# A change to a kernel

A Trainium2 kernel in Tile for eight cores. Each change is traced through the code before it is run; then its result is given, and at the end why.

## The inputs

From the reference program:

~~~python
kernel_name = 'mk_seq_postln_d1_jaxref_r4_3f31a7'
_drawn_inputs = setup_float32
def setup_float32(seed: int=0):
    np.random.seed(seed)
    _w = jnp.asarray
    def _L0_attn_setup():
        import math
        import jax, jax.numpy as jnp
        import numpy as np
        NUM_HEADS = 32
        HIDDEN = 1024
        HEAD_DIM = HIDDEN // NUM_HEADS
        NEG_INF = -1e+30
        def _alibi_slopes(n: int) -> jnp.ndarray:
            cp2 = 2 ** math.floor(math.log2(n))
            base = 2.0 ** (-2.0 ** (-(math.log2(cp2) - 3)))
            slopes = base ** np.arange(1, cp2 + 1, dtype=np.float64)
            if cp2 != n:
                extra_base = 2.0 ** (-2.0 ** (-(math.log2(2 * cp2) - 3)))
                rem = min(cp2, n - cp2)
                extra = extra_base ** np.arange(1, 1 + 2 * rem, 2, dtype=np.float64)
                slopes = np.concatenate([slopes, extra])
            return jnp.asarray(slopes, dtype=jnp.float32)
        key = jax.random.key(0)
        k1, k2, k3 = jax.random.split(key, 3)
        B, S = (2, 512)
        hidden_states = jax.random.normal(k1, (B, S, HIDDEN), dtype=jnp.float32)
        Wqkv = jax.random.normal(k2, (HIDDEN, NUM_HEADS * HEAD_DIM + 2 * HEAD_DIM), dtype=jnp.float32) * 0.02
        Wo = jax.random.normal(k3, (HIDDEN, HIDDEN), dtype=jnp.float32) * 0.02
        return {'hidden_states': hidden_states, 'Wqkv': Wqkv, 'Wo': Wo}
    _L0_attn_in = _L0_attn_setup()
    def _L0_ffn_setup():
        import jax, jax.numpy as jnp
        import numpy as np
        GROUP_SIZE = 128
        QMAX = 7.0
        QMIN = -8.0
        def quantize_dequantize(w):
            out_f, in_f = w.shape
            wg = w.reshape(out_f, in_f // GROUP_SIZE, GROUP_SIZE)
            absmax = jnp.max(jnp.abs(wg), axis=-1, keepdims=True)
            scale = absmax / QMAX
            safe_scale = jnp.where(scale > 0, scale, 1.0)
            q = jnp.clip(jnp.round(wg / safe_scale), QMIN, QMAX)
            wq = q * scale
            return wq.reshape(out_f, in_f)
        key = jax.random.key(0)
        k1, k2, k3 = jax.random.split(key, 3)
        B, S, D_IN, D_OUT = (4, 512, 1024, 1024)
        x = jax.random.normal(k1, (B, S, D_IN), dtype=jnp.float32)
        weight = jax.random.normal(k2, (D_OUT, D_IN), dtype=jnp.float32) * 0.02
        bias = jax.random.normal(k3, (D_OUT,), dtype=jnp.float32) * 0.02
        return {'x': x, 'weight': weight, 'bias': bias}
    _L0_ffn_in = _L0_ffn_setup()
    _d = {'L0_attn_hidden_states': _L0_attn_in['hidden_states'], 'L0_attn_Wqkv': _L0_attn_in['Wqkv'], 'L0_attn_Wo': _L0_attn_in['Wo'], 'L0_ffn_weight': _L0_ffn_in['weight'], 'L0_ffn_bias': _L0_ffn_in['bias']}
    _x0 = _d['L0_attn_hidden_states']
    _d['L0_attn_hidden_states'] = jax.random.normal(jax.random.fold_in(jax.random.key(0), 1), (4, 1024, 1024), dtype=_x0.dtype)
    del _x0
    return _d
def setup_float32(seed=0):
    import zlib
    import numpy as np
    out = dict(_drawn_inputs(seed))
    spreads = {}
    factors = {'L0_ffn_bias': 3.407}
    for name, (base, spread) in spreads.items():
        noise = np.random.default_rng([zlib.crc32(name.encode()), seed]).standard_normal(out[name].shape)
        drawn = base * np.exp(spread * noise) if base else spread * noise
        out[name] = jnp.asarray(drawn.astype(out[name].dtype))
    for name, factor in factors.items():
        out[name] = (out[name] * factor).astype(out[name].dtype)
    return out
def setup_inputs():
    return {k: jnp.asarray(v).astype(jnp.bfloat16) for k, v in setup_float32(0).items()}
~~~

## The kernel

This version passes the check below. Parts that the changes do not touch are left out, as marked.

~~~python
import math
import ml_dtypes
import numpy as np
import concourse.bass as bass
from concourse import mybir
from concourse.libnrt import PhysicalAddress, get_dma_mask_from_physical, logical_to_physical_core_id
AF = mybir.ActivationFunctionType
ALU = mybir.AluOpType
AX = mybir.AxisListType
ET = mybir.EngineType
BF = mybir.dt.bfloat16
F32 = mybir.dt.float32
I32 = mybir.dt.int32
H = 1024
NHEAD = 32
D = 32
EPS = 1e-5
MAGIC = 12582912.0
ARRIVAL = (0, 1, 3, 5, 4, 7, 2, 6)
NAUG = 3
# ... lines 21 to 23 left out
    base = 2.0 ** (-(2.0 ** (-(math.log2(NHEAD) - 3))))
# ... lines 25 to 27 left out
    for _ in range(n):
# ... lines 29 to 49 left out
    am = np.zeros((4, 5, NAUG, 512), bf)
# ... lines 51 to 54 left out
        am[r, 0, g], am[r, 1, g] = hi, lo
# ... lines 56 to 75 left out
def _exact(tc, ins, out, dist_d, id_d):
    nc = tc.nc
    x, wqkv, wo = ins["L0_attn_hidden_states"], ins["L0_attn_Wqkv"], ins["L0_attn_Wo"]
    wf, bias = ins["L0_ffn_weight"], ins["L0_ffn_bias"]
# ... lines 80 to 85 left out
    ):
        ident = wp.tile([128, 128], BF, name="x_id")
        nc.sync.dma_start(out=ident[:], in_=id_d[:, :])
        wq = wp.tile([128, 8, H + 64], BF, name="x_wq")
        nc.sync.dma_start(out=wq[:], in_=wqkv[:, :].rearrange("(t p) n -> p t n", p=128))
        wos = wp.tile([128, 8, H], BF, name="x_wo")
        nc.sync.dma_start(out=wos[:], in_=wo[:, :].rearrange("(t p) n -> p t n", p=128))
        bb = wp.tile([128, H], BF, name="x_bb")
# ... lines 94 to 98 left out
        epst = wp.tile([128, 1], F32, name="x_eps")
        nc.vector.memset(epst[:], EPS)
        wall = wp.tile([128, 8, H], BF, name="x_wall")
        wk4 = wp.tile([128, 8, 4, 32], BF, name="x_wk4")
        nc.vector.tensor_copy(wk4[:], wq[:, :, None, H:H + 32].broadcast_to([128, 8, 4, 32]))
        def transpose8(dst, src):
            tp = pg.tile([128, 8, 128], BF, name="x_tp", tag="g")
# ... lines 106 to 124 left out
        xT = wp.tile([128, 8, H], BF, name="x_xT")
# ... lines 126 to 128 left out
        def norm(r):
            bs = wk.tile([128, 2, 6], F32, name="x_bs")
            for hh in range(2):
                nc.vector.bn_stats(bs[:, hh, :], r[:, 512 * hh:512 * hh + 512])
            ag = wk.tile([128, 2], F32, name="x_ag")
# ... lines 134 to 138 left out
        with tc.For_i(0, 4, 1) as b:
# ... lines 140 to 153 left out
            with tc.For_i(0, 1024, 128) as q0:
# ... lines 155 to 167 left out
                at = wk.tile([128, H], BF, name="x_at")
                for h in range(NHEAD):
                    g, r = divmod(h, 4)
                    sl = slice(32 * r, 32 * r + 32)
                    sp = ps.tile([128, 2, 512], F32, name="x_s")
# ... lines 173 to 189 left out
                aT = wk.tile([128, 8, 128], BF, name="x_aT")
                transpose8(aT[:], at)
                r = wk.tile([128, H], F32, name="x_r")
                for hh in range(2):
                    rp = pg.tile([128, 512], F32, name="x_rp", tag="g")
# ... lines 195 to 201 left out
                for hh in range(2):
                    up = pg.tile([128, 512], F32, name="x_up", tag="g")
# ... lines 204 to 211 left out
def kernel(tc, ins, outs):
# ... lines 213 to 228 left out
    pid = nc.sync.partition_id()
# ... lines 230 to 235 left out
    ):
# ... lines 237 to 239 left out
        wq = wp.tile([128, 8, H], BF, name="wq")
        wos = wp.tile([128, 8, H], BF, name="wos")
        ident = wp.tile([128, 128], BF, name="ident")
        ptab = wp.tile([128, 256], BF, name="ptab")
        am = wp.tile([128, NAUG, 512], BF, name="am")
        eh = wp.tile([128, 8, NHEAD - 4 * NAUG], F32, name="eh")
        vh = wp.tile([128, 8, NHEAD - 4 * NAUG, 33], BF, name="vh")
        sel = wp.tile([128, 8], F32, name="sel")
        wsh = wk.tile([128, 8, 128], BF, name="wsh", tag="rq")
        bb = wp.tile([128, H], BF, name="bb")
# ... lines 250 to 262 left out
        ones = wp.tile([128, 1], BF, name="ones")
        nc.vector.memset(ones[:], 1.0 / H)
        epst = wp.tile([128, 1], F32, name="epst")
# ... lines 266 to 278 left out
        rcs = wp.tile([128, 4, NHEAD], F32, name="rcs")
# ... lines 280 to 286 left out
        vv = wp.tile([128, 8, 32], BF, name="vv")
        krv = wk.tile([128, 8, 64], BF, name="krv", tag="rT")
        wall = wp.tile([128, 8, 8, 128], BF, name="wall")
        every = [wp.tile([128, 8, H], BF, name=f"every{j}") for j in range(4)]
        fin = xo
        xT = wp.tile([128, 8, 512], BF, name="xT")
        kt = wp.tile([128, 8, 128], BF, name="kt")
        va = wp.tile([128, 8, 33], BF, name="va")
        qt = [wp.tile([128, 512], BF, name=f"qt{g}") for g in range(8)]
        NP = 3
        pt = [wp.tile([128, 4, H], BF, name=f"pt{i}") for i in range(NP)]
# ... lines 298 to 300 left out
        with tc.collective(replica_groups=[list(range(8))], shared_outs=[krv[:], vv[:], wall[:], flags[:]] + [e[:] for e in every], sems=22) as cc, tc.manual_schedule(engines={ET.PE, ET.DVE, ET.Activation}):
            k_sem, w_sem, v_sem = cc.sems[0], cc.sems[1], cc.sems[6]
# ... lines 303 to 320 left out
            for j in range(4):
                tp = psg.tile([128, 8, 128], BF, name="tp", tag="gen")
# ... lines 323 to 344 left out
            for arm in tc.SwitchCoreId([ET.Pool], n=128):
                dst = PhysicalAddress.from_phys(logical_to_physical_core_id(arm.logical ^ 1))
                mask = get_dma_mask_from_physical(arm.pa.phys, dst.phys)
                n = bin(get_dma_mask_from_physical(dst.phys, arm.pa.phys)).count("1")
                cc.remote_dma(krv[:], kto[:], remote_sem=k_sem, pid=dst.pnc, routing_id=dst.rid, dma_engine_mask=mask)
                cc.remote_dma(vv[64:128], vv[0:64], remote_sem=v_sem, pid=dst.pnc, routing_id=dst.rid, dma_engine_mask=mask)
                cc.wait_inc(k_sem, n, acquire=[krv[:]])
                cc.wait_inc(v_sem, n, acquire=[vv[64:128]])
# ... lines 353 to 361 left out
            def qproj(g, c0, c1):
                st = {}
                def piece(t0, t1):
                    if t0 == 0:
                        st["qp"] = psg.tile([128, c1 - c0], F32, name="qp", tag="gen")
                    for t in range(t0, t1):
                        nc.tensor.matmul(st["qp"][:], wq[:, t, 128 * g:128 * g + 128], xT[:, t, c0:c1], start=(t == 0), stop=(t == 7))
                    if t1 == 8:
                        nc.vector.tensor_copy(qt[g][:, c0:c1], st["qp"][:])
                return lambda: piece(0, 4), lambda: piece(4, 8)
            def vheads(g):
                h0 = 4 * (g - NAUG)
                nc.gpsimd.tensor_tensor(out=vh[:, :, h0:h0 + 4, :], in0=va[:, :, None, :].broadcast_to([128, 8, 4, 33]), in1=eh[:, :, h0:h0 + 4, None].broadcast_to([128, 8, 4, 33]), op=ALU.mult)
            def wprep():
# ... lines 376 to 381 left out
                wc = wk.tile([128, 8, 128], BF, name="wc", tag="aT")
                wT = wk.tile([128, H], BF, name="wT", tag="rT")
                nc.vector.tensor_reduce(out=amx[:], in_=wsh[:], axis=AX.X, op=ALU.max, apply_absolute_value=True)
                nc.vector.tensor_scalar(out=scl[:], in0=amx[:], scalar1=1.0 / 7.0, scalar2=None, op0=ALU.mult)
                nc.vector.tensor_scalar(out=saf[:], in0=scl[:], scalar1=0.0, scalar2=None, op0=ALU.is_le)
                nc.vector.tensor_tensor(out=saf[:], in0=saf[:], in1=scl[:], op=ALU.add)
                nc.vector.reciprocal(saf[:], saf[:])
                def scales():
                    nc.gpsimd.tensor_tensor(out=wf32[:], in0=wsh[:], in1=saf[:, :, None].broadcast_to([128, 8, 128]), op=ALU.mult)
                def rounds():
                    nc.vector.tensor_scalar(out=wf32[:], in0=wf32[:], scalar1=MAGIC, scalar2=MAGIC, op0=ALU.add, op1=ALU.subtract)
                def clips():
                    nc.vector.tensor_scalar(out=wf32[:], in0=wf32[:], scalar1=7.0, scalar2=-8.0, op0=ALU.min, op1=ALU.max)
                    nc.gpsimd.tensor_tensor(out=wf32[:], in0=wf32[:], in1=scl[:, :, None].broadcast_to([128, 8, 128]), op=ALU.mult)
                    nc.gpsimd.tensor_tensor(out=idw[:], in0=ident[:, None, :].broadcast_to([128, 8, 128]), in1=sel[:, :, None].broadcast_to([128, 8, 128]), op=ALU.mult)
                def sums(h):
                    nc.vector.tensor_reduce(out=ws[:, h:h + 1], in_=wf32[:, 4 * h:4 * h + 4, :], axis=AX.XY, op=ALU.add)
                    if h:
                        nc.vector.tensor_scalar(out=ws[:, 0:1], in0=ws[:, 0:1], scalar1=ws[:, 1:2], scalar2=1.0, op0=ALU.add, op1=ALU.add)
                        nc.vector.tensor_scalar(out=ws[:, 0:1], in0=ws[:, 0:1], scalar1=-1.0 / H, scalar2=None, op0=ALU.mult)
                def centre(h):
                    sl = slice(4 * h, 4 * h + 4)
                    nc.vector.scalar_tensor_tensor(out=wc[:, sl, :], in0=wf32[:, sl, :], scalar=ws[:, 0:1], in1=idw[:, sl, :], op0=ALU.add, op1=ALU.add)
                def share():
                    wtp = psg.tile([128, 8, 128], BF, name="wtp", tag="gen")
                    for t in range(8):
                        nc.tensor.transpose(wtp[:, t, :], wc[:, t, :], ident[:])
                    nc.vector.tensor_copy(wT[:], wtp[:].rearrange("p a b -> p (a b)"))
                    inc = cc.remote_dma_broadcast_einops(wall[:].rearrange("p r i o -> p r (i o)"), wT[:], remote_sem=w_sem, repeat="R p f -> S p R f")
                    cc.wait_inc(w_sem, inc, acquire=[wall[:]])
                return scales, rounds, clips, lambda: sums(0), lambda: sums(1), lambda: centre(0), lambda: centre(1), share
            npt = [0]
            def attention(j, g, at):
                P = pt[npt[0] % NP]
                npt[0] += 1
                blocks = [(2 * j + 1, 64, 64)] + [(kb, 0, 128) for kb in range(2 * j, -1, -1)]
                units, cur, width = [], [], 0
                for b in blocks:
                    if width + b[2] > 512:
                        units.append(cur)
                        cur, width = [], 0
                    cur.append(b)
                    width += b[2]
                units.append(cur)
                def scores(u, col):
                    n = sum(b[2] for b in u)
                    sp = [pss.tile([128, 2, 512], F32, name="sp", tag="s") for _ in range(2)]
                    o = 0
                    for bi, (kb, c0, w) in enumerate(u):
                        c = 128 * j + c0
                        for r in range(4):
                            nc.tensor.matmul(sp[r // 2][:, r % 2, o:o + w], kt[32 * r:32 * r + 32, kb, :], qt[g][32 * r:32 * r + 32, c:c + w], start=(bi == 0), stop=(g >= NAUG), skip_group_check=True)
                        if g < NAUG:
                            for r in range(4):
                                nc.tensor.matmul(sp[r // 2][:, r % 2, o:o + w], ptab[32 * r:32 * r + 5, 128:256], am[32 * r:32 * r + 5, g, c - 64 * kb:c - 64 * kb + w], start=False, stop=True, skip_group_check=True)
                        o += w
                    for a in range(2):
                        nc.scalar.activation(P[:, 2 * a:2 * a + 2, col:col + n], sp[a][:, :, 0:n], AF.Exp)
                nb = len(blocks)
# ... lines 441 to 448 stand in the diff
                            mv = va[:, kb, :] if g < NAUG else vh[:, kb, 4 * (g - NAUG) + r, :]
                            nc.tensor.matmul(pv[:, r, :], P[:, r, 128 * bi:128 * bi + 128], mv, start=(r == 0 and bi == 0), stop=(bi == nb - 1), skip_group_check=True)
                    if b1 == nb:
# ... lines 452 to 457 stand in the diff
                for u in units:
                    steps.append((lambda u=u, col=col: scores(u, col), mask if b0 == 0 else None, lambda b0=b0, b1=b0 + len(u): pvs(b0, b1)))
# ... lines 460 to 499 stand in the diff
                    tp = psg.tile([128, 8, 128], BF, name="atp", tag="gen")
                    for t in range(8):
                        nc.tensor.transpose(tp[:, t, :], at[:, t, :], ident[:])
                    st["aT"] = wk.tile([128, 8, 128], BF, name="aT")
                    nc.vector.tensor_copy(st["aT"][:], tp[:])
                    st["rT"] = wk.tile([128, 8, 128], BF, name="rT")
                    st["rq"] = wk.tile([128, 8, 128], BF, name="rq")
                def wo_b(ho):
                    if ho % 4 == 0:
                        st["rp"] = psg.tile([128, 4, 128], F32, name="rp", tag="gen")
                    rp = st["rp"]
                    for t in range(8):
                        nc.tensor.matmul(rp[:, ho % 4, :], wos[:, t, 128 * ho:128 * ho + 128], st["aT"][:, t, :], start=(t == 0), stop=(t == 7), skip_group_check=True)
                    if ho % 4 == 3:
                        sl = slice(ho - 3, ho + 1)
# ... lines 515 to 531 stand in the diff
                        rstd = wk.tile([128, 1], F32, name="rstd")
                        rsqrt(rstd[:], v[:, 1:2])
                        e.tensor_tensor(out=v[:, 2:3], in0=v[:, 1:2], in1=rstd[:], op=ALU.mult)
                    e.tensor_scalar(out=v[:, 3:4], in0=v[:, 0:1], scalar1=-EPS, scalar2=EPS * EPS, op0=ALU.mult, op1=ALU.add)
                    st["v"] = v
                    st["u"] = wk.tile([128, 2, 512], F32, name="u")
                    st["bs"] = wk.tile([128, 2, 6], F32, name="bs")
# ... lines 539 to 545 stand in the diff
                    if q % 4 == 3:
                        nc.vector.scalar_tensor_tensor(out=st["u"][:, hh, :], in0=bb[:, 512 * hh:512 * hh + 512], scalar=st["v"][:, 2:3], in1=up[:], op0=ALU.mult, op1=ALU.add)
                        later.append(lambda: nc.vector.bn_stats(st["bs"][:, hh, :], st["u"][:, hh, :]))
                def ln():
# ... lines 550 to 557 stand in the diff
                        e.tensor_tensor(out=w[:, 0:1], in0=ag[:, 1:2], in1=st["v"][:, 3:4], op=ALU.add)
                        rsqrt(w[:, 1:2], w[:, 0:1])
                    e.tensor_scalar(out=w[:, 2:3], in0=ag[:, 0:1], scalar1=-1.0, scalar2=w[:, 1:2], op0=ALU.mult, op1=ALU.mult)
                    st["w"] = w
                def norm():
# ... lines 563 to 595 stand in the diff
                e.tensor_scalar(out=c[:, 2, :], in0=f, scalar1=1e34, scalar2=None, op0=ALU.is_le)
                e.tensor_tensor(out=c[:, 0, :], in0=c[:, 0, :], in1=c[:, 1, :], op=ALU.mult)
                cb = wk.tile([128, 128], BF, name="cb", bufs=1)
                e.tensor_tensor(out=cb[:], in0=c[:, 0, :], in1=c[:, 2, :], op=ALU.mult)
                return cb
            def gather(cb):
                cp = psg.tile([128, 1], F32, name="cp", tag="gen")
                nc.tensor.matmul(cp[:], cb[:], one[:], start=True, stop=True)
                nc.scalar.activation(mine[:, 0:1], cp[:], AF.Identity, bias=c128[:, 0:1], scale=-1.0)
                inc = cc.remote_dma_broadcast_einops(flags[:], mine[:], remote_sem=cc.sems[14], repeat="R p f -> S p R f")
                cc.wait_inc(cc.sems[14], inc, acquire=[flags[:]])
            def verdict():
                fs = wk.tile([128, 1], BF, name="fs", bufs=1)
                with nc.allow_low_precision("counts"):
                    nc.vector.tensor_reduce(out=fs[:], in_=flags[:], axis=AX.XY, op=ALU.max)
                fp = psg.tile([1, 1], F32, name="fp", tag="gen")
                nc.tensor.matmul(fp[:], fs[:], one[:], start=True, stop=True)
# ... lines 613 to 707 stand in the diff
            fill[2] += [lambda: vheads(4)]
            fill[5] += [lambda: vheads(5)]
            fill[7] += [lambda: vheads(6)]
            fill[9] += [lambda: vheads(7)]
            after = dict(zip((1, 4, 5, 8, 9, 10, 11, 14), wprep_))
            def back(v):
                if n[0] == 0:
                    v[1]()
                if pend and pend[0][1] is not None:
                    pend[0][1]()
                slot()
                v[2]()
                while later:
                    later.pop(0)()
                n[0] += 1
                if n[0] in after:
                    after[n[0]]()
                if v[3] is not None:
                    v[3]()
            def queue(fs):
                for q, f in enumerate(fs):
                    if q < len(fill):
# ... lines 730 to 736 stand in the diff
                    s_()
                    if (j, g, si) == (3, 0, 1):
                        for f in qproj(0, 0, 384):
                            f()
                    if (j, g, si) == (3, 0, 0):
# ... lines 742 to 784 stand in the diff
~~~

## The check

Each version is built for the chip and then run in the instruction-level simulator with its race detector on. The run must end, and the outputs must be finite and agree with the reference within bounds. A version can fail by a data race, a semaphore race, a deadlock, NaN or inf, wrong values, a read of memory that it has not written, or a refusal by the build. The simulator fills memory that was never written with NaN and refuses most reads of bytes that still belong to an earlier tile. Tile gives a tile its slot at its first write; tiles of one tag take their slots in the order in which the code first writes them, while other ready work may be reordered; a deadlock over slots is found when the kernel is built.

## Change 1, to the kernel above

~~~diff
--- before.py
+++ after.py
@@ -441,8 +441,8 @@
                 st = {}
                 def pvs(b0, b1):
                     if b0 == 0:
-                        st["pv"] = psg.tile([128, 4, 33], F32, name="pv", tag="gen")
-                    pv = st["pv"]
+                        st["t"] = psg.tile([128, 272], F32, name="pv", tag="gen")
+                    pv = st["t"][:, 0:132].rearrange("p (r d) -> p r d", r=4)
                     for r in range(4):
                         for bi in range(b0, b1):
                             kb = blocks[bi][0]
@@ -452,6 +452,8 @@
                         rc = rcs[:, j, 4 * g:4 * g + 4].rearrange("p (r o) -> p r o", o=1)
                         nc.vector.reciprocal(rc, pv[:, :, 32:33])
                         nc.vector.tensor_tensor(out=at[:, g, :].rearrange("p (r d) -> p r d", r=4), in0=pv[:, :, 0:32], in1=rc.broadcast_to([128, 4, 32]), op=ALU.mult)
+                        while hooks:
+                            hooks.pop(0)(st["t"][:, 264:266])
                 def mask():
                     nc.vector.tensor_tensor(out=P[:, :, 64:192], in0=P[:, :, 64:192], in1=ptab[:, None, 0:128].broadcast_to([128, 4, 128]), op=ALU.mult)
                 steps, col, b0 = [], 64, 0
@@ -460,40 +462,71 @@
                     col += sum(b[2] for b in u)
                     b0 += len(u)
                 return steps, P
-            def attention0(p, at):
+            def attention20(g, at):
                 P = pt[npt[0] % NP]
                 npt[0] += 1
-                blocks = [(1, 64, 64), (0, 0, 128)]
-                Pv = P[:].rearrange("p h (s c) -> p h s c", c=512)
-                def scores():
+                if g < NP:
+                    nc.gpsimd.memset(P[:, :, 256:320], 0.0)
+                Pv = P[:].rearrange("p h (s c) -> p h s c", c=256)
+                st = {}
+                def pieces(blocks):
                     sp = [pss.tile([128, 2, 512], F32, name="sp", tag="s") for _ in range(2)]
-                    for k in range(2):
-                        g, o = 2 * p + k, 192 * k
-                        for kb, c, w in blocks:
+                    o = 0
+                    for j, kb, c0, w in blocks:
+                        c = 128 * j + c0
+                        for r in range(4):
+                            nc.tensor.matmul(sp[r // 2][:, r % 2, o:o + w], kt[32 * r:32 * r + 32, kb, :], qt[g][32 * r:32 * r + 32, c:c + w], start=(o == 0), stop=(g >= NAUG), skip_group_check=True)
+                        if g < NAUG:
                             for r in range(4):
-                                nc.tensor.matmul(sp[r // 2][:, r % 2, o:o + w], kt[32 * r:32 * r + 32, kb, :], qt[g][32 * r:32 * r + 32, c:c + w], start=(o == 0), stop=(g >= NAUG), skip_group_check=True)
-                            if g < NAUG:
-                                for r in range(4):
-                                    nc.tensor.matmul(sp[r // 2][:, r % 2, o:o + w], ptab[32 * r:32 * r + 5, 128:256], am[32 * r:32 * r + 5, g, c - 64 * kb:c - 64 * kb + w], start=False, stop=True, skip_group_check=True)
-                            o += w
+                                nc.tensor.matmul(sp[r // 2][:, r % 2, o:o + w], ptab[32 * r:32 * r + 5, 128:256], am[32 * r:32 * r + 5, g, c - 64 * kb:c - 64 * kb + w], start=False, stop=True, skip_group_check=True)
+                        o += w
+                    return sp
+                def scores1():
+                    sp = pieces([(0, 1, 64, 64), (0, 0, 0, 128), (2, 5, 64, 64), (2, 4, 0, 128)])
                     for a in range(2):
-                        nc.scalar.activation(Pv[:, 2 * a:2 * a + 2, :, 64:256], sp[a][:, :, 0:384].rearrange("p h (s c) -> p h s c", c=192), AF.Exp)
+                        nc.scalar.activation(Pv[:, 2 * a:2 * a + 2, 0:2, 64:256], sp[a][:, :, 0:384].rearrange("p h (s c) -> p h s c", c=192), AF.Exp)
+                def scores2():
+                    sp = pieces([(2, kb, 0, 128) for kb in (3, 2, 1, 0)])
+                    for a in range(2):
+                        nc.scalar.activation(P[:, 2 * a:2 * a + 2, 512:1024], sp[a][:], AF.Exp)
                 def mask():
-                    for k in range(2):
-                        (nc.vector if p == 1 else nc.gpsimd).tensor_tensor(out=Pv[:, :, k, 64:192], in0=Pv[:, :, k, 64:192], in1=ptab[:, None, 0:128].broadcast_to([128, 4, 128]), op=ALU.mult)
-                def pvs():
-                    pv = psg.tile([128, 8, 33], F32, name="pv0", tag="gen")
-                    for k in range(2):
-                        g = 2 * p + k
+                    nc.vector.tensor_tensor(out=Pv[:, :, 0:2, 64:192], in0=Pv[:, :, 0:2, 64:192], in1=ptab[:, None, None, 0:128].broadcast_to([128, 4, 2, 128]), op=ALU.mult)
+                def pvs(bs):
+                    if bs[0][0] == 0:
+                        st["t"] = psg.tile([128, 272], F32, name="pv0", tag="gen")
+                    pv = st["t"][:, 0:264].rearrange("p (c r d) -> p c r d", c=2, r=4)
+                    for n_, (ci, kb, col) in enumerate(bs):
                         for r in range(4):
-                            for bi in range(2):
-                                kb = blocks[bi][0]
-                                mv = va[:, kb, :] if g < NAUG else vh[:, kb, 4 * (g - NAUG) + r, :]
-                                nc.tensor.matmul(pv[:, 4 * k + r, :], Pv[:, r, k, 128 * bi:128 * bi + 128], mv, start=(k == 0 and r == 0 and bi == 0), stop=(bi == 1), skip_group_check=True)
-                    rc = rcs[:, 0, 8 * p:8 * p + 8].rearrange("p (r o) -> p r o", o=1)
-                    nc.vector.reciprocal(rc, pv[:, :, 32:33])
-                    nc.vector.tensor_tensor(out=at[:, 2 * p:2 * p + 2, :].rearrange("p g (r d) -> p (g r) d", r=4), in0=pv[:, :, 0:32], in1=rc.broadcast_to([128, 8, 32]), op=ALU.mult)
-                return [(scores, mask, pvs)], P
+                            mv = va[:, kb, :] if g < NAUG else vh[:, kb, 4 * (g - NAUG) + r, :]
+                            nc.tensor.matmul(pv[:, ci, r, :], P[:, r, col:col + 128], mv, start=(col == 0 and r == 0), stop=(kb == 0), skip_group_check=True)
+                    if bs[-1][2] == 896:
+                        rc = rcs[:, 0:3:2, 4 * g:4 * g + 4]
+                        nc.vector.reciprocal(rc.rearrange("p c (r o) -> p c r o", o=1), pv[:, :, :, 32:33])
+                        nc.vector.tensor_tensor(out=at[:, :, g, :].rearrange("p c (r d) -> p c r d", r=4), in0=pv[:, :, :, 0:32], in1=rc.rearrange("p c (r o) -> p c r o", o=1).broadcast_to([128, 2, 4, 32]), op=ALU.mult)
+                        while hooks:
+                            hooks.pop(0)(st["t"][:, 264:266])
+                return [
+                    (scores1, mask, lambda: pvs([(0, 1, 0), (0, 0, 128), (1, 5, 256), (1, 4, 384)])),
+                    (scores2, None, lambda: pvs([(1, 3, 512), (1, 2, 640), (1, 1, 768), (1, 0, 896)])),
+                ], P
+            hooks = []
+            def store(j):
+                base = {0: 6, 1: 14}.get(j)
+                for arm in tc.SwitchCoreId([ET.Pool, ET.SP], n=128):
+                    r = arm.logical % 8
+                    if r != 0:
+                        dst = PhysicalAddress.from_phys(logical_to_physical_core_id(arm.logical - r))
+                        mask = get_dma_mask_from_physical(arm.pa.phys, dst.phys)
+                        cc.remote_dma(every[j][:, r, :], fin[j][:], remote_sem=cc.sems[2 + j] if base is None else cc.sems[base + r], pid=dst.pnc, routing_id=dst.rid, dma_engine_mask=mask)
+                    else:
+                        n = [bin(get_dma_mask_from_physical(logical_to_physical_core_id(arm.logical + d), arm.pa.phys)).count("1") for d in range(8)]
+                        for s in range(8) if base is None else ARRIVAL:
+                            if s and base is not None:
+                                cc.wait_inc(cc.sems[base + s], n[s], acquire=[every[j][:, s, :]])
+                            elif s == 1:
+                                cc.wait_inc(cc.sems[2 + j], sum(n[1:]), acquire=[every[j][:]])
+                            ov = out[s // 2].rearrange("(c two) h -> c two h", two=2)
+                            nc.sync.dma_start(out=ov[128 * j:128 * j + 128, s % 2, :], in_=fin[j][:] if s == 0 else every[j][:, s, :])
             def post(j, at):
                 st = {}
                 def tr():
@@ -515,17 +548,21 @@
                         nc.vector.tensor_tensor(out=st["rT"][:, sl, :], in0=rp[:], in1=xT[:, sl, 128 * j:128 * j + 128], op=ALU.add)
                         eng = nc.gpsimd if ho == 3 else nc.vector
                         eng.tensor_tensor(out=st["rq"][:, sl, :], in0=st["rT"][:, sl, :], in1=st["rT"][:, sl, :], op=ALU.mult)
-                def stats():
-                    sp_ = psg.tile([128, 2], F32, name="stp", tag="gen")
+                def stats(sp_=None):
+                    if sp_ is None:
+                        if j > 1:
+                            hooks.append(stats)
+                            return
+                        sp_ = pss.tile([128, 2], F32, name="stp", tag="s")[:]
                     for k, src in enumerate((st["rT"], st["rq"])):
                         for t in range(8):
-                            nc.tensor.matmul(sp_[:, k:k + 1], src[:, t, :], ones[:], start=(k == 0 and t == 0), stop=(t == 7), skip_group_check=True)
+                            nc.tensor.matmul(sp_[:, k:k + 1], src[:, t, :], ones[:], start=(j < 2 and k == 0 and t == 0), stop=(t == 7), skip_group_check=True)
                     mv = wk.tile([128, 2], F32, name="mv")
-                    nc.vector.tensor_copy(mv[:], sp_[:])
+                    nc.vector.tensor_copy(mv[:], sp_)
                     v = wk.tile([128, 4], F32, name="vv")
-                    e = nc.vector if j == 1 else nc.gpsimd
+                    e = nc.vector if j < 2 else nc.gpsimd
                     e.tensor_scalar(out=v[:, 0:1], in0=mv[:, 0:1], scalar1=mv[:, 0:1], scalar2=mv[:, 1:2], op0=ALU.mult, op1=ALU.subtract)
-                    if j == 1:
+                    if j < 2:
                         nc.scalar.activation(v[:, 2:3], v[:, 0:1], AF.Sqrt, bias=epst[:, 0:1], scale=-1.0)
                     else:
                         e.tensor_scalar(out=v[:, 1:2], in0=v[:, 0:1], scalar1=-1.0, scalar2=EPS, op0=ALU.mult, op1=ALU.add)
@@ -539,7 +576,7 @@
                 def ffn_q(q):
                     hh = q // 4
                     if q % 4 == 0:
-                        st["up"] = psg.tile([128, 512], F32, name="up", tag="gen")
+                        st["up"] = psg.tile([128, 512], F32, name="up", tag="gen") if j > 1 else pss.tile([128, 512], F32, name="up", tag="s")
                     up = st["up"]
                     for t in range(2 * (q % 4), 2 * (q % 4) + 2):
                         nc.tensor.matmul(up[:], st["rT"][:, t, :], wall[:, 4 * hh:4 * hh + 4, t, :], start=(t == 0), stop=(t == 7))
@@ -550,8 +587,8 @@
                     ag = wk.tile([128, 2], F32, name="ag")
                     nc.vector.bn_aggr(ag[:], st["bs"][:].rearrange("p a b -> p (a b)"))
                     w = wk.tile([128, 3], F32, name="w3")
-                    e = nc.vector if j == 1 else nc.gpsimd
-                    if j == 1:
+                    e = nc.vector if j < 2 else nc.gpsimd
+                    if j < 2:
                         nc.scalar.activation(w[:, 0:1], ag[:, 1:2], AF.Sqrt, bias=st["v"][:, 3:4])
                         nc.vector.reciprocal(w[:, 1:2], w[:, 0:1])
                     else:
@@ -563,33 +600,18 @@
                     w = st["w"]
                     nc.scalar.activation(fin[j][:], st["u"][:].rearrange("p a b -> p (a b)"), AF.Identity, bias=w[:, 2:3], scale=w[:, 1:2])
                 def send():
-                    sem = cc.sems[2 + j]
-                    for arm in tc.SwitchCoreId([ET.Pool, ET.SP], n=128):
-                        r = arm.logical % 8
-                        if r != 0:
-                            dst = PhysicalAddress.from_phys(logical_to_physical_core_id(arm.logical - r))
-                            mask = get_dma_mask_from_physical(arm.pa.phys, dst.phys)
-                            cc.remote_dma(every[j][:, r, :], fin[j][:], remote_sem=cc.sems[14 + r] if j == 1 else sem, pid=dst.pnc, routing_id=dst.rid, dma_engine_mask=mask)
-                        else:
-                            for s in ARRIVAL if j == 1 else range(8):
-                                n = [bin(get_dma_mask_from_physical(logical_to_physical_core_id(arm.logical + d), arm.pa.phys)).count("1") for d in range(8)]
-                                if s and j == 1:
-                                    cc.wait_inc(cc.sems[14 + s], n[s], acquire=[every[j][:, s, :]])
-                                elif s == 1:
-                                    cc.wait_inc(sem, sum(n[1:]), acquire=[every[j][:]])
-                                ov = out[s // 2].rearrange("(c two) h -> c two h", two=2)
-                                nc.sync.dma_start(out=ov[128 * j:128 * j + 128, s % 2, :], in_=fin[j][:] if s == 0 else every[j][:, s, :])
+                    store(j)
                 wo_ = [lambda q=q: wo_b(q) for q in range(8)]
                 ff = [lambda q=q: ffn_q(q) for q in range(8)]
                 if j == 3:
-                    return [[tr], wo_[0:1], wo_[1:2], wo_[2:3], wo_[3:4], wo_[4:5], wo_[5:6], wo_[6:8], ff[0:1] + [stats], ff[1:2], ff[2:3], ff[3:4], ff[4:6], ff[6:7], ff[7:8], [ln], [], [], [norm, send]]
+                    return [[tr]] + [wo_[q:q + 1] for q in range(6)] + [wo_[6:8], [], ff[0:1], ff[1:2] + [stats], ff[2:3], ff[3:4], ff[4:6], ff[6:8], [ln], [], [norm, send]]
                 if j == 2:
-                    return [[tr], wo_[0:4], wo_[4:8], ff[0:1] + [stats], ff[1:3], ff[3:4], ff[4:8], [ln], [norm, send]]
-                return tr, wo_, ff, stats, ln, norm, send
+                    return [[tr] + wo_[0:1], wo_[1:4], wo_[4:6], wo_[6:8], ff[0:2] + [stats], ff[2:3], ff[3:5], ff[5:8], [ln], [norm, send]]
+                return tr, wo_, ff, stats, ln, norm, send, st
             def judge():
                 e = nc.gpsimd
                 f = rcs[:].rearrange("p a b -> p (a b)")
-                c = wk.tile([128, 3, 128], F32, name="cmp", tag="u")
+                c = wk.tile([128, 3, 128], F32, name="cmp", tag="at")
                 e.tensor_tensor(out=c[:, 0, :], in0=f, in1=gt[:], op=ALU.mult)
                 e.tensor_scalar(out=c[:, 0, :], in0=c[:, 0, :], scalar1=1e20, scalar2=None, op0=ALU.is_le)
                 e.tensor_scalar(out=c[:, 1, :], in0=f, scalar1=1e-30, scalar2=None, op0=ALU.is_ge)
@@ -613,95 +635,60 @@
                 fi = wk.tile([1, 1], I32, name="fi", bufs=1)
                 nc.vector.tensor_copy(fi[:], fp[:])
                 return nc.values_load(fi[0:1, 0:1], min_val=0, max_val=16384)
-            def post_last(at):
-                j = 0
-                aT = wk.tile([128, 8, 128], BF, name="aT")
-                rT = wk.tile([128, 8, 128], BF, name="rT")
-                rq = wk.tile([128, 8, 128], BF, name="rq")
-                st = {}
-                def res():
-                    st["rp"] = pss.tile([128, 8, 128], F32, name="rp0", tag="s")
-                    for ho in range(8):
-                        nc.tensor.matmul(st["rp"][:, ho, :], ident[:], xT[:, ho, 0:128], start=(ho % 4 == 0), stop=False, skip_group_check=True)
-                def tr(p):
-                    tp = psg.tile([128, 4, 128], BF, name="atp0", tag="gen")
-                    for k in range(4):
-                        nc.tensor.transpose(tp[:, k, :], at[:, 2 * p + k, :], ident[:])
-                    nc.vector.tensor_copy(aT[:, 2 * p:2 * p + 4, :], tp[:])
-                def wo_g(p, h0=0, h1=8):
-                    for ho in range(h0, h1):
-                        for g in (2 * p, 2 * p + 1):
-                            nc.tensor.matmul(st["rp"][:, ho, :], wos[:, g, 128 * ho:128 * ho + 128], aT[:, g, :], start=False, stop=(g == 7), skip_group_check=True)
-                def tail(extra):
-                    rp = st["rp"]
-                    nc.vector.tensor_copy(rT[:, 0:4, :], rp[:, 0:4, :])
-                    nc.scalar.copy(rT[:, 4:8, :], rp[:, 4:8, :])
-                    nc.vector.tensor_tensor(out=rq[:, 0:4, :], in0=rT[:, 0:4, :], in1=rT[:, 0:4, :], op=ALU.mult)
-                    nc.scalar.activation(rq[:, 4:8, :], rT[:, 4:8, :], AF.Square)
-                    sp_ = pss.tile([128, 2], F32, name="stp0", tag="s")
-                    ups = [psg.tile([128, 512], F32, name="up0", tag="gen") for _ in range(2)] + [pss.tile([128, 2, 512], F32, name="up1", tag="s") for _ in range(2)]
-                    v = wk.tile([128, 4], F32, name="vv")
-                    mv = wk.tile([128, 2], F32, name="mv")
-                    u = wk.tile([128, 4, 256], F32, name="u")
-                    bs = wk.tile([128, 4, 6], F32, name="bs0")
-                    for _ in range(6):
-                        nc.tensor.matmul(ups[2][:, 1, 0:256], ident[:], xT[:, 0, 0:256], start=True, stop=True)
-                    extra()
-                    for q in range(4):
-                        up = ups[q][:, 0:256] if q < 2 else ups[q][:, 0, 0:256]
-                        for t in range(8):
-                            nc.tensor.matmul(up, rT[:, t, :], wall[:, 2 * q:2 * q + 2, t, :], start=(t == 0), stop=(t == 7))
-                        if q == 0:
-                            for k, src in enumerate((rT, rq)):
-                                for t in range(8):
-                                    nc.tensor.matmul(sp_[:, k:k + 1], src[:, t, :], ones[:], start=(k == 0 and t == 0), stop=(t == 7), skip_group_check=True)
-                            nc.vector.tensor_copy(mv[:], sp_[:])
-                            nc.vector.scalar_tensor_tensor(out=v[:, 0:1], in0=mv[:, 0:1], scalar=mv[:, 0:1], in1=mv[:, 1:2], op0=ALU.mult, op1=ALU.subtract)
-                            nc.scalar.activation(v[:, 2:3], v[:, 0:1], AF.Sqrt, bias=epst[:, 0:1], scale=-1.0)
-                            nc.vector.tensor_scalar(out=v[:, 3:4], in0=v[:, 0:1], scalar1=-EPS, scalar2=EPS * EPS, op0=ALU.mult, op1=ALU.add)
-                        nc.vector.scalar_tensor_tensor(out=u[:, q, :], in0=bb[:, 256 * q:256 * q + 256], scalar=v[:, 2:3], in1=up, op0=ALU.mult, op1=ALU.add)
-                        nc.vector.bn_stats(bs[:, q, :], u[:, q, :])
-                    ag = wk.tile([128, 2], F32, name="ag")
-                    nc.vector.bn_aggr(ag[:], bs[:].rearrange("p a b -> p (a b)"))
-                    w = wk.tile([128, 3], F32, name="w3")
-                    nc.scalar.activation(w[:, 0:1], ag[:, 1:2], AF.Sqrt, bias=v[:, 3:4])
-                    nc.vector.reciprocal(w[:, 1:2], w[:, 0:1])
-                    nc.vector.scalar_tensor_tensor(out=w[:, 2:3], in0=ag[:, 0:1], scalar=-1.0, in1=w[:, 1:2], op0=ALU.mult, op1=ALU.mult)
-                    nc.scalar.activation(fin[0][:, 512:1024], u[:, 2:4, :].rearrange("p a b -> p (a b)"), AF.Identity, bias=w[:, 2:3], scale=w[:, 1:2])
-                    nc.vector.tensor_scalar(out=fin[0][:, 0:512], in0=u[:, 0:2, :].rearrange("p a b -> p (a b)"), scalar1=ag[:, 0:1], scalar2=w[:, 1:2], op0=ALU.subtract, op1=ALU.mult)
-                    for arm in tc.SwitchCoreId([ET.Pool, ET.SP], n=128):
-                        r = arm.logical % 8
-                        if r != 0:
-                            dst = PhysicalAddress.from_phys(logical_to_physical_core_id(arm.logical - r))
-                            mask = get_dma_mask_from_physical(arm.pa.phys, dst.phys)
-                            cc.remote_dma(every[j][:, r, :], fin[j][:], remote_sem=cc.sems[6 + r], pid=dst.pnc, routing_id=dst.rid, dma_engine_mask=mask)
-                        else:
-                            for s in ARRIVAL:
-                                if s:
-                                    n = bin(get_dma_mask_from_physical(logical_to_physical_core_id(arm.logical + s), arm.pa.phys)).count("1")
-                                    cc.wait_inc(cc.sems[6 + s], n, acquire=[every[j][:, s, :]])
-                                ov = out[s // 2].rearrange("(c two) h -> c two h", two=2)
-                                nc.sync.dma_start(out=ov[128 * j:128 * j + 128, s % 2, :], in_=fin[j][:] if s == 0 else every[j][:, s, :])
-                return res, tr, wo_g, tail
+            def tail(st, extra):
+                rT, rq = st["rT"], st["rq"]
+                ups = [pss.tile([128, 512], F32, name="up1", tag="s") for _ in range(3)]
+                v = wk.tile([128, 4], F32, name="vv")
+                mv = wk.tile([128, 2], F32, name="mv")
+                u = wk.tile([128, 4, 256], F32, name="u")
+                bs = wk.tile([128, 4, 6], F32, name="bs0")
+                def ffn(q, t0, t1):
+                    for t in range(t0, t1):
+                        nc.tensor.matmul(ups[q][:, 0:256], rT[:, t, :], wall[:, 2 * q:2 * q + 2, t, :], start=(t == 0), stop=(t == 7))
+                def evac(q):
+                    nc.vector.scalar_tensor_tensor(out=u[:, q, :], in0=bb[:, 256 * q:256 * q + 256], scalar=v[:, 2:3], in1=ups[q][:, 0:256], op0=ALU.mult, op1=ALU.add)
+                    nc.vector.bn_stats(bs[:, q, :], u[:, q, :])
+                ffn(0, 0, 4)
+                ffn(1, 0, 4)
+                sp_ = psg.tile([128, 2], F32, name="stp1", tag="gen")
+                ffn(0, 4, 8)
+                for k, src in enumerate((rT, rq)):
+                    for t in range(8):
+                        nc.tensor.matmul(sp_[:, k:k + 1], src[:, t, :], ones[:], start=(k == 0 and t == 0), stop=(t == 7), skip_group_check=True)
+                nc.vector.tensor_copy(mv[:], sp_[:])
+                nc.vector.scalar_tensor_tensor(out=v[:, 0:1], in0=mv[:, 0:1], scalar=mv[:, 0:1], in1=mv[:, 1:2], op0=ALU.mult, op1=ALU.subtract)
+                nc.scalar.activation(v[:, 2:3], v[:, 0:1], AF.Sqrt, bias=epst[:, 0:1], scale=-1.0)
+                nc.vector.tensor_scalar(out=v[:, 3:4], in0=v[:, 0:1], scalar1=-EPS, scalar2=EPS * EPS, op0=ALU.mult, op1=ALU.add)
+                evac(0)
+                ffn(1, 4, 8)
+                evac(1)
+                extra()
+                ffn(2, 0, 8)
+                evac(2)
+                ups.append(psg.tile([128, 256], F32, name="up3", tag="gen"))
+                ffn(3, 0, 8)
+                evac(3)
+                ag = wk.tile([128, 2], F32, name="ag")
+                nc.vector.bn_aggr(ag[:], bs[:].rearrange("p a b -> p (a b)"))
+                w = wk.tile([128, 3], F32, name="w3")
+                nc.scalar.activation(w[:, 0:1], ag[:, 1:2], AF.Sqrt, bias=v[:, 3:4])
+                nc.vector.reciprocal(w[:, 1:2], w[:, 0:1])
+                nc.vector.scalar_tensor_tensor(out=w[:, 2:3], in0=ag[:, 0:1], scalar=-1.0, in1=w[:, 1:2], op0=ALU.mult, op1=ALU.mult)
+                nc.scalar.activation(fin[1][:, 512:1024], u[:, 2:4, :].rearrange("p a b -> p (a b)"), AF.Identity, bias=w[:, 2:3], scale=w[:, 1:2])
+                nc.vector.tensor_scalar(out=fin[1][:, 0:512], in0=u[:, 0:2, :].rearrange("p a b -> p (a b)"), scalar1=ag[:, 0:1], scalar2=w[:, 1:2], op0=ALU.subtract, op1=ALU.mult)
+                store(1)
             fill = []
             def slot():
                 for f in fill.pop(0) if fill else []:
                     f()
             stream, box = [], {}
-            for j in (3, 2, 1):
+            for j in (3, 20, 1):
                 for g in range(8):
                     def unit(j=j, g=g):
                         if g == 0:
-                            box[j] = wk.tile([128, 8, 128], BF, name="at")
-                        return attention(j, g, box[j]), box[j]
+                            box[j] = wk.tile([128, 8, 128], BF, name="at") if j != 20 else wq[:, 0:2, :].rearrange("p c (g d) -> p c g d", g=8)
+                        return (attention20(g, box[j]) if j == 20 else attention(j, g, box[j])), box[j]
                     stream.append((j, g, unit))
-            at0 = []
-            def unit0(p):
-                if p == 0:
-                    at0.append(wk.tile([128, 8, 128], BF, name="at"))
-                return attention0(p, at0[0]), at0[0]
-            for p in range(4):
-                stream.append((0, p, lambda p=p: unit0(p)))
             wprep_ = wprep()
             fill = [[f] for k in range(3, 8) for f in qproj(k, 0, 512)] + [[f] for k in range(1, 3) for f in qproj(k, 0, 384)]
             fill[1] += [lambda: vheads(3)]
@@ -730,7 +717,7 @@
                         fill[q] = fill[q] + f
                     else:
                         fill.append(f)
-            n, pend, post1, later, left = [0], [], [], [], []
+            n, pend, later = [0], [], []
             for j, g, unit in stream:
                 (steps, P), at = unit()
                 for si, (s_, mask_, pv_) in enumerate(steps):
@@ -742,43 +729,33 @@
                         for f in qproj(1, 384, 512) + qproj(2, 384, 512):
                             f()
                     fin_ = None
-                    if g == 7 and si == len(steps) - 1:
-                        if j == 1:
-                            def fin_(at=at):
-                                while len(fill) > 1:
-                                    slot()
-                                left.extend(fill.pop())
-                                post1.extend(post(1, at))
-                        else:
-                            def fin_(j=j, at=at):
-                                queue(post(j, at))
-                                if j == 2:
-                                    for t in pt:
-                                        nc.gpsimd.memset(t[:, :, 512:576], 0.0)
+                    if g == 7 and si == len(steps) - 1 and j != 1:
+                        def fin_(j=j, at=at):
+                            queue(post(3, at) if j == 3 else post(2, at[:, 1]))
                     pend.append((s_, mask_, pv_, fin_))
                     if len(pend) == 3:
-                        if post1 and not fill:
-                            tr, wo_, ff, stats, ln, norm, send = post1
-                            fill += [[tr], []]
                         back(pend.pop(0))
-            res, tr0, wo0, tail = post_last(at0[0])
             nc.scalar.activation(dum[:], P[:, 0, 64:65], AF.Sqrt)
             pend[1][1]()
-            for f in left + wo_[0:4] + [lambda: tr0(0)] + wo_[4:8] + [res, lambda: wo0(0)] + ff[0:1] + [stats, pend[0][2]] + ff[1:4]:
-                f()
-            later.pop(0)()
-            for f in ff[4:8] + [pend[1][2]]:
-                f()
-            later.pop(0)()
+            def run(fs):
+                for f in fs:
+                    f()
+            tr0, wo0, ff0, stats0, ln0, norm0, send0, _ = post(0, box[20][:, 0])
+            tr1, wo1, ff1, _, _, _, _, st1 = post(1, box[1])
+            slot()
+            pend[0][2]()
+            slot()
+            pend[1][2]()
+            while fill:
+                slot()
+            run(later)
+            later.clear()
             cb = judge()
-            for f in [ln, norm, send]:
-                f()
-            wo0(1, 0, 4)
-            tr0(2)
-            wo0(1, 4, 8)
-            wo0(2)
-            wo0(3)
-            tail(lambda: gather(cb))
+            run([tr0] + wo0 + [tr1] + ff0[0:2] + wo1[0:2] + [stats0] + ff0[2:4] + wo1[2:4] + ff0[4:8])
+            run(later)
+            later.clear()
+            run([ln0, norm0, send0] + wo1[4:8])
+            tail(st1, lambda: gather(cb))
             unsafe = verdict()
     with tc.If(unsafe > 0):
         _exact(tc, ins, out, dist_d, id_d)
~~~

### Trace

1. The diff, hunk by hunk.
 - Hunk 1: the `pv` tile of `attention` becomes `st["t"]` [128, 272] F32 (1088 bytes, one bank, tag "gen"). `pv` is columns 0:132.
 - Hunk 2: after the evacuation of `pv`, entries of `hooks` run on columns 264:266.
 - Hunk 3: `attention0` becomes `attention20`, treating blocks 0 and 2 together (two steps per g, `Pv` with c=256, a Pool memset of `P[:, :, 256:320]`, `rcs[:, 0:3:2]`). `store(j)` takes over the sends, with sems 6+r, 14+r and 2+j.
 - Hunk 4: `stats` goes through `hooks` for j > 1 and through tag "s" for j < 2.
 - Hunks 5 and 6: `up` moves to tag "s" for j < 2, and `ln` uses the vector path for j < 2.
 - Hunk 7: `send` calls `store`, the slot lists for j = 3 and 2 change, and `cmp` takes tag "at".
 - Hunk 8: `post_last` becomes `tail`, the stream becomes (3, 20, 1), and `box[20]` lives in `wq[:, 0:2, :]`.
 - Hunks 9 and 10: `fin_` queues posts only for 3 and 20, and the epilogue after the loop is rewritten with `run`, `slot` and `later`.

2. Stats inside the `pv` bank. Could columns 264:266 accumulate onto old data, given `start=(j < 2 and ...)` is False? The first `pv` matmul has start True at r == 0, which clears the written-bits of the whole 2 KiB bank. The Trainium skill's PSUM page says a later matmul without the flag overwrites where the bit is clear. Columns 264 and 265 are touched by no `pv` matmul (132 or 264 columns used), so each first matmul overwrites and the next seven add. That place holds.

3. Zeros in `P`. The first pair reads `P[:, r, 0:128]` and 256:384. The exponentials fill 64:256 and 320:512. The memset of 256:320 is done for g = 0, 1, 2, where `npt` is 8, 9, 10, hence pt 2, 0, 1: all three buffers. Their last readers from j = 3 are g = 5, 6, 7, and each has gone through `back` when the memset is emitted or stands earlier in program order (g = 7 is backed before unit (20, 2)). Who writes 0:64 lies in lines left out; no printed line of the change writes there.

4. Shapes of block 2. Its units are kb 5 and 4 in 256:512, then 3, 2, 1, 0 in 512:1024, four times 128. The `am` offset for kb = 0 is 256:384, under 512. `rcs[:, 0:3:2]` names j = 0 and 2, matching `ci` 0 and 1 and `at[:, 0]`, `at[:, 1]`. In-range everywhere.

5. `box[20]` over `wq`. Do pending `qproj` matmuls still need it? `fill` starts with 5*2 + 2*2 = 14 lists, consumed by backs 0 to 13. The first write of `box[20]` is in back 17. The printed readers of `wq` precede it.

6. Step counts, for the slot timing. For j = 3 the blocks are 64 + 7*128, split 448 and 512: two steps per g, 16 in all. For j = 20, two steps per g: 16. For j = 1, 64 + 3*128 = 448: one step per g, 8. Indices run 0 to 39. `back` fires when `pend` reaches 3, so backs 0 to 37 happen and 38, 39 stay in `pend`.

7. Post 3 is queued at the end of back 15, with `fill` empty, as 18 lists. Backs 16 to 31 take lists 0 to 15. List 10 (back 26) appends `stats` to `hooks`; back 27 ends a `pv` and runs it. List 12 (back 28) has `ff[3]`, which reads `st["v"]`: already set. `later` is emptied in backs 28 and 30, and list 15 (`ln`, back 31) finds both halves of `st["bs"]` written.

8. Post 2 is queued at the end of back 31, onto the two leftovers `[]` and `[norm, send]`. It has ten lists: 0 `tr`+wo0, 1 wo1:4, 2 wo4:6, 3 wo6:8, 4 ff0:2+stats, 5 ff2, 6 ff3:5, 7 ff5:8, 8 `ln`, 9 `norm`, `send`. Backs 32 to 37 take lists 0 to 5. Lists 6 to 9 remain. The stats hook of list 4 runs in back 36, whose single step ends its `pv`, so `v` exists for `ff[3]`.

9. The epilogue with those lists: `slot()` runs list 6; `pend[0][2]()` runs only the pvs of step 38; `slot()` runs list 7; `pend[1][2]()`; then `while fill: slot()` runs lists 8 and 9; only then `run(later)`. Is `bn_stats` executed before `ln`? `ffn_q` does not run it: `later.append(lambda: nc.vector.bn_stats(st["bs"][:, hh, :], ...))`. List 6 holds `ff[3]`, which appends half 0; list 7 holds `ff[7]`, which appends half 1. The flush `while later: later.pop(0)()` stands only in `back`, which is no longer called, and `slot` itself is just `for f in fill.pop(0)`. The old epilogue popped `later` explicitly before `ln`.

10. So list 8 emits `nc.vector.bn_aggr(ag[:], st["bs"][...])` while no instruction has written this `bs` tile. It was made in `stats` for j = 2 by `wk.tile([128, 2, 6], ..., name="bs")`, and its only writers are the two lambdas. They come after in program order, on the same DVE queue. A dependency tracker sees a write after a read, so no wait can put them first. The read meets a tile without a write: never-written bytes, or those of the earlier `bs` tile of post 3. `norm` and `send` for j = 2 then use the result.

11. Remaining places. For j = 0, `run(later)` stands before `ln0`, so both halves exist. `tail` calls `bn_stats` directly in `evac`. `store` for j = 0 and 1 uses sems 7 to 13 and 15 to 21, distinct from 14 of `gather`. `cmp` is 1536 bytes against 2048 for `at`.

12. Weighing. Nothing found elsewhere is certain; the `bn_aggr` of block 2 before its `bn_stats` happens on every schedule, since program order itself is wrong. The forecast is a refused read of a tile not yet written, with NaN in the output of block 2 as the lesser alternative.

Verdict before the run: it reads memory that it has not written, or goes out of bounds (chance of passing: 4 in 100).

### Result

The version read memory that it had not written, or went out of bounds.

~~~text
concourse.bass_interp.WorkerFailure: Worker process crashed during simulation: 1 (exit code 1), 2 (exit code 1), 3 (exit code 1), 4 (exit code 1), 5 (exit code 1), 6 (exit code 1), 7 (exit code 1), 8 (exit code 1)
Worker 1 raised RuntimeError: Attempt to read data for sbuf tensor bs_3248 (id: 84) accessed memory that's uninitialized
(The other workers' errors are in this exception's `raised`, and on stderr.)
~~~

## Trying a fix

Steps 9 and 10 found it: `bs_3248` in the message is the `bs` tile of post 2, read by `bn_aggr` in list 8 while both `bn_stats` lambdas still wait in `later`. The repair must flush `later` after list 7 and before `while fill:`; post 0 already flushes before `ln0`.

~~~diff
--- before.py
+++ after.py
@@ -747,8 +747,8 @@
             slot()
             pend[1][2]()
+            run(later)
+            later.clear()
             while fill:
                 slot()
-            run(later)
-            later.clear()
             cb = judge()
             run([tr0] + wo0 + [tr1] + ff0[0:2] + wo1[0:2] + [stats0] + ff0[2:4] + wo1[2:4] + ff0[4:8])
~~~

After the second `slot()`, `later` holds exactly the two `bn_stats` lambdas of post 2, and both `u` halves are written. The moved flush puts both before `ln`, whose list is the first that `while fill:` runs. Lists 8 and 9 append nothing to `later`, so it stays empty until post 0. No tile or semaphore is added. The risk left is a second fault in the rewritten epilogue or in `attention20`, hidden because the workers stopped here; the printed parts show none. Chance of passing: 87 in 100.

The patched version passed the check.

The run confirms that `bn_aggr` of block 2 now follows both its `bn_stats`, with the outputs within bounds; the patched version was not run on a chip. The patch cures the fault by program order alone and gives up no part of the change. Half 0 could be flushed earlier, after `pend[0][2]()`; no other hunk was tested alone.

## Why change 1 failed

The rule comes from the code: `ffn_q` does not execute `bn_stats`, it only queues it with `later.append(...)`. Before the change, two explicit `later.pop(0)()` calls, after `ff[1:4]` and `ff[4:8]`, did this for block 1 before its `ln`, and `back` emptied `later` for block 2.

On a chip the result would be wrong as well (not run): the Trainium skill's TensorE page makes the Vector queue strict FIFO, so `bn_aggr` would take stale bytes and block 2's rows would be wrong.

The trace in hindsight. The forecast was right. Step 10 decided it, resting on the counts of steps 6 to 9; recounted, these agree with the code, and the patched version, which changes only the place of the flush, passed. Step 10 left open "never-written bytes, or those of the earlier `bs` tile"; the message says uninitialized. Step 12's alternative of NaN in the output did not come first. Step 3 left the writer of columns 0:64 of `P` to left-out lines; the patched version, which leaves that part alone, shows no fault there in its run. No second fault appeared.

To carry over. When an epilogue runs queued work directly instead of through the loop's driver, check what else the driver did per trip, here emptying `later`, and that every deferred writer is emitted before its reader.
